# A change to a kernel

A Trainium2 kernel in Tile for eight cores. Each change is traced through the code before it is run; then its result is given, and at the end why.

## The inputs

From the reference program:

~~~python
kernel_name = 'mk_adaln_ffn_d1_seqx_r4_637a3e'
_drawn_inputs = setup_float32
def setup_float32(seed: int=0):
    np.random.seed(seed)
    _w = jnp.asarray
    def _rec_inputs():
        import jax
        import jax.numpy as jnp
        _rk = jax.random.key(0)
        x = -0.000125 + 0.9999 * jax.random.normal(jax.random.fold_in(_rk, 1), (32, 64, 256), jnp.float32)
        _lenS = 64 - jax.random.randint(jax.random.fold_in(_rk, 7), (32,), 0, max(1, 64 // 4) + 1, jnp.int32)
        _lenS2 = 64 - jax.random.randint(jax.random.fold_in(_rk, 8), (32,), 0, max(1, 64 // 4) + 1, jnp.int32)
        cond_1024 = jax.random.uniform(jax.random.fold_in(_rk, 11), (32, 256), jnp.float32, 0.0, 0.999927)
        return (x, cond_1024)
    x, cond_1024 = _rec_inputs()
    def _L0_cond_setup():
        import jax, jax.numpy as jnp
        import numpy as np
        DT = 0.001
        key = jax.random.key(0)
        k1, k2 = jax.random.split(key)
        inputs = jax.random.normal(k1, (16, 512, 256), dtype=jnp.float32)
        initial_state = jax.random.uniform(k2, (16, 256), dtype=jnp.float32)
        return {'inputs': inputs, 'initial_state': initial_state}
    _L0_cond_all = _L0_cond_setup()
    _L0_cond_in = {k: v for k, v in _L0_cond_all.items() if k in ()}
    del _L0_cond_all
    def _L0_ffn_setup():
        import jax, jax.numpy as jnp
        import numpy as np
        HID, FFN, E, K = (256, 1024, 8, 2)
        CAP_FACTOR = 1.25
        key = jax.random.key(0)
        k1, k2, k3, k4 = jax.random.split(key, 4)
        B, T = (4, 512)
        x = jax.random.normal(k1, (B, T, HID), dtype=jnp.float32)
        router_w = jax.random.normal(k2, (E, HID), dtype=jnp.float32) * 0.02
        w1 = jax.random.normal(k3, (E, HID, FFN), dtype=jnp.float32) * 0.02
        w2 = jax.random.normal(k4, (E, FFN, HID), dtype=jnp.float32) * 0.02
        return {'x': x, 'router_w': router_w, 'w1': w1, 'w2': w2}
    _L0_ffn_all = _L0_ffn_setup()
    _L0_ffn_in = {k: v for k, v in _L0_ffn_all.items() if k in ('router_w', 'w1', 'w2')}
    del _L0_ffn_all
    return {'x': x, 'cond_1024': cond_1024, 'L0_ffn_router_w': _L0_ffn_in['router_w'], 'L0_ffn_w1': _L0_ffn_in['w1'], 'L0_ffn_w2': _L0_ffn_in['w2']}
def setup_float32(seed=0):
    import zlib
    import numpy as np
    out = dict(_drawn_inputs(seed))
    spreads = {}
    factors = {}
    for name, (base, spread) in spreads.items():
        noise = np.random.default_rng([zlib.crc32(name.encode()), seed]).standard_normal(out[name].shape)
        drawn = base * np.exp(spread * noise) if base else spread * noise
        out[name] = jnp.asarray(drawn.astype(out[name].dtype))
    for name, factor in factors.items():
        out[name] = (out[name] * factor).astype(out[name].dtype)
    return out
def setup_inputs():
    return {k: jnp.asarray(v).astype(jnp.bfloat16) for k, v in setup_float32(0).items()}
~~~

## The kernel

This version passes the check below.

~~~python
import numpy as np
import ml_dtypes
import concourse.bass as bass
from concourse import mybir
from concourse.kernels.custom_comms import mesh
BF = mybir.dt.bfloat16
F32 = mybir.dt.float32
I32 = mybir.dt.int32
I8 = mybir.dt.int8
U32 = mybir.dt.uint32
ALU = mybir.AluOpType
ACT = mybir.ActivationFunctionType
AX = mybir.AxisListType
R = 8
J = 16
H = 256
F = 1024
CAP = 640
BIG = 2.0**100
EARLY = 64
OFF = 256
FIX = float(2**24)
RATE = float(np.float32(0.001)) * FIX
G = [list(range(R))]
def input_shard_spec():
    eight = ("core_a", "core_b", "hbm")
    return {
        "x": (eight, None, None),
        "cond_1024": (eight, None),
        "L0_ffn_w1": (eight, None, None),
        "L0_ffn_w2": (eight, None, None),
    }
def _bf(a):
    return np.ascontiguousarray(a.astype(ml_dtypes.bfloat16))
def _tables():
    p = np.arange(128)
    ident = np.eye(128)
    upper = p[:, None] <= p[None, :]
    iota_e = np.tile(np.arange(8), (128, 2))
    iota_j = np.tile(np.arange(1, J + 1) - OFF, (128, 8))
    mine = p[:, None] // J == np.arange(8)[None, :]
    before = p[None, :8] < p[:, None] // J
    token = np.stack([p + 1, p + 129], 1)
    return _bf(np.concatenate([upper - OFF * ident, iota_e, iota_j, mine, before, token], 1))
def kernel(tc, ins, outs):
    nc = tc.nc
    x, cond, rw = ins["x"], ins["cond_1024"], ins["L0_ffn_router_w"]
    w1, w2 = ins["L0_ffn_w1"], ins["L0_ffn_w2"]
    out = outs[0]
    ov = out.rearrange("(s g b) t h -> (b t) s g h", s=R, g=2)
    V, A, P, T, S = nc.vector, nc.scalar, nc.gpsimd, nc.tensor, nc.sync
    tables = _tables()
    t1 = nc.inline_tensor(tables, name="t1")
    with tc.sbuf_pool(name="sb", bufs=1) as sb, tc.psum_pool(name="ps", bufs=8) as ps:
        def bank(shape, dtype, name):
            return ps.tile(shape, dtype, name=name, tag="bank")
        xs = sb.tile([128, 2, H], BF, name="xs")
        c1 = sb.tile([128, tables.shape[1]], BF, name="c1")
        one = sb.tile([128, 128], BF, name="one")
        cr = sb.tile([128, H], BF, name="cr")
        w1s = sb.tile([128, 2, F], BF, name="w1s")
        w2s = sb.tile([128, 8, H], BF, name="w2s")
        cd = sb.tile([128, H], BF, name="cd")
        tri = sb.tile([128, 65], BF, name="tri")
        ind = sb.tile([128, 2, 65], BF, name="ind")
        ident = [sb.tile([128, 128], BF, name=f"ident{i}") for i in range(2)]
        rwts = sb.tile([128, 2, 2, 10], BF, name="rwt")
        rwt = [rwts[:, i] for i in range(2)]
        void = sb.tile([128, 10], BF, name="eight")
        toks = sb.tile([128, 9], F32, name="toks")
        A.preload_act_table(ACT.Gelu)
        V.memset(cd[:], 0.0)
        V.memset(cr[:], 0.0)
        V.memset(one[:], 1.0)
        S.dma_start(out=xs[:], in_=x.rearrange("(g b) t h -> (b t) g h", b=2))
        for b in range(2):
            S.dma_start(out=cd[b * 64 : b * 64 + 4], in_=cond[:, :])
        S.dma_start(out=cr[0:R], in_=rw[:, :])
        S.dma_start(out=c1[:], in_=t1[:])
        third = ((0, 3), (3, 6), (6, 8))
        for a, b in third:
            S.dma_start(out=w1s[:, :, a * 128 : b * 128], in_=w1[0, :, a * 128 : b * 128].rearrange("(k p) f -> p k f", p=128))
        for a, b in third:
            S.dma_start(out=w2s[:, a:b], in_=w2[0, a * 128 : b * 128].rearrange("(k p) h -> p k h", p=128))
        V.memset(tri[:], 1.0)
        V.memset(toks[:], 0.0)
        V.memset(ind[:], 1000.0)
        for i in range(2):
            V.memset(ident[i][:], 1.0 - 2 * i)
            V.memset(rwt[i], (2 * i - 1) * BIG)
        V.memset(void[:, 0:8], 0.0)
        V.memset(void[:, 8:10], BIG / 256)
        def select(t, pattern, base, mult, op):
            P.affine_select(t, t, pattern, op, 0.0, base=base, channel_multiplier=mult)
        half = [slice(b * 64, b * 64 + 64) for b in range(2)]
        for b in range(2):
            select(tri[half[b]], [[1, 65]], -1, -1, ALU.is_ge)
        for b in range(2):
            select(ind[half[b]], [[-2, 2], [0, 65]], -b, 1, ALU.is_equal)
        for i in range(2):
            select(ident[i][:], [[-1, 128]], 0, 1, ALU.is_equal)
        upoff = c1[:, 0:128]
        ones = one[:]
        iota_e = c1[:, 128:144].rearrange("p (k e) -> p k e", k=2)
        iota_j = c1[:, 144:272].rearrange("p (e j) -> p e j", e=8)
        mine = c1[:, 272:280]
        before = c1[:, 280:288]
        token = c1[:, 288:290]
        tokens = sb.tile([128, 256], BF, name="tokens")
        xall = [sb.tile([128, R, H], BF, name=f"xall{g}") for g in range(2)]
        cntr = sb.tile([128, R, 2], BF, name="cntr")
        tokr = sb.tile([128, R, 9], F32, name="tokr")
        info = sb.tile([128, 3], BF, name="info")
        xr = [sb.tile([128, R, J], BF, name=f"xr{k}") for k in range(2)]
        sall = sb.tile([128, R, 256], BF, name="sall")
        pieces = ((0, 1), (1, 1), (2, 1), (3, 2), (5, 2), (7, 1))
        yall = [sb.tile([128, n, H], BF, name=f"yall{s}") for s, n in pieces]
        ysrc = [yall[i][:, s, :] for i, (s0, n) in enumerate(pieces) for s in range(n)]
        o = sb.tile([128, R, 2, H], BF, name="o")
        def expert(xr, early, gates):
            ht = sb.tile([128, 8, 128], BF, name="ht")
            groups = ((0, 2), (2, 2), (4, 2), (6, 1), (7, 1))
            h1 = [bank([128, fs, 128], F32, "h1") for f0, fs in groups]
            def up(i, k):
                f0, fs = groups[i]
                for f in range(fs):
                    fo = (f0 + f) * 128
                    T.matmul(h1[i][:, f, :], lhsT=w1s[:, k, fo : fo + 128], rhs=xr[k][:], start=k == 0 and f == 0, stop=k == 1 and f == fs - 1)
            for i, (f0, fs) in enumerate(groups):
                up(i, 0)
                up(i, 1)
                A.activation(ht[:, f0 : f0 + fs, :], h1[i][:], ACT.Gelu, scale=1000.0)
            early()
            gs = gates()
            ysend = sb.tile([128, H], BF, name="ysend")
            cut = (0, 96, H)
            y = [bank([128, cut[c + 1] - cut[c]], F32, "y") for c in range(2)]
            for f in range(8):
                for c in (1, 0):
                    T.matmul(y[c][:], lhsT=ht[:, f, :], rhs=w2s[:, f, cut[c] : cut[c + 1]], start=f == 0, stop=f == 7)
            A.mul(ysend[:, 0 : cut[1]], y[0][:], gs)
            V.tensor_tensor(out=ysend[:, cut[1] : H], in0=y[1][:], in1=gs.to_broadcast([128, H - cut[1]]), op=ALU.mult)
            return ysend
        def dispatch(stok, d):
            xsend = [sb.tile([128, 8, J], BF, name=f"xsend{k}") for k in range(2)]
            xt = [[bank([128, 4, J], F32, "xt") for h in range(2)] for k in range(2)]
            for g in (1, 0):
                for k in range(2):
                    for h in range(2):
                        T.matmul(xt[k][h][:], lhsT=stok[:, g, k * 128 : (k + 1) * 128], rhs=d[:, g, h * 4 : h * 4 + 4].rearrange("p e j -> p (e j)"), start=g == 1, stop=g == 0)
            for k in range(2):
                A.copy(xsend[k][:, 0:4], xt[k][0][:])
                V.tensor_copy(xsend[k][:, 4:8], xt[k][1][:])
            return xsend
        with tc.manual_schedule(engines={mybir.EngineType.PE, mybir.EngineType.DVE, mybir.EngineType.Activation}):
            with tc.collective(
                replica_groups=G, shared_outs=[xall[0][:], xall[1][:], cntr[:], tokr[:], info[:], xr[0][:], xr[1][:], *(y[:] for y in yall)], sems=3 + len(pieces)
            ) as cc:
                junk = bank([128, 128], F32, "junk")
                def warm(n, columns=128):
                    for _ in range(n):
                        T.matmul(junk[:, 0:columns], lhsT=one[:], rhs=one[:, 0:columns], start=True, stop=True)
                lg = [bank([128, 10], F32, f"lg{g}") for g in range(2)]
                warm(18)
                for g in range(2):
                    T.matmul(lg[g][:], lhsT=one[:], rhs=void[:], start=True, stop=False)
                rx = sb.tile([128, 2, H], BF, name="rx")
                A.activation(rx[:, 1, 128:H], xs[:, 1, 128:H], ACT.Relu)
                for g, w in ((1, 128), (0, H)):
                    V.tensor_scalar(out=rx[:, g, 0:w], in0=xs[:, g, 0:w], scalar1=0.0, scalar2=None, op0=ALU.max)
                cum = [[bank([128, 2, 65], F32, f"cum{g}{b}") for b in range(2)] for g in range(2)]
                for g in (1, 0):
                    for k in range(2):
                        for b in range(2):
                            T.matmul(cum[g][b][:, k], lhsT=rx[half[b], g, k * 128 : (k + 1) * 128], rhs=tri[half[b]], start=k == 0, stop=False)
                    for k in range(2):
                        for b in range(2):
                            T.matmul(cum[g][b][:, k], lhsT=cd[half[b], k * 128 : (k + 1) * 128], rhs=ind[half[b], g], start=False, stop=k == 1)
                warm(0)
                crt = bank([128, 2, 2, R], F32, "crt")
                for k in range(2):
                    for i in range(2):
                        T.matmul(crt[:, i, k, :], lhsT=cr[:, k * 128 : (k + 1) * 128], rhs=ident[i][:, 0:R], start=True, stop=True)
                warm(4)
                sts = [sb.tile([128, 2, 128], BF, name=f"st{g}") for g in range(2)]
                st = sts[0]
                fl = sb.tile([128, 2, 2, 65], BF, name="fl")
                c24 = [sb.tile([128, 2, 2, 65], I32, name=f"c24_{g}") for g in range(2)]
                top = [c[:].bitcast(I8).rearrange("p b k (t q) -> p b k t q", q=4)[:, :, :, :, 3] for c in c24]
                for g in (1, 0):
                    V.tensor_scalar(out=c24[g][:, 1], in0=cum[g][1][:], scalar1=RATE, scalar2=None, op0=ALU.mult)
                    A.mul(c24[g][:, 0], cum[g][0][:], RATE)
                P.tensor_copy(fl[:, 1], top[1][:, 1])
                A.copy(fl[:, 0], top[1][:, 0])
                P.tensor_tensor(
                    out=sts[1][:].rearrange("p k (b t) -> p k b t", b=2), in0=fl[:, :, :, 1:65].rearrange("p b k t -> p k b t"), in1=fl[:, :, :, 0:64].rearrange("p b k t -> p k b t"), op=ALU.subtract
                )
                V.tensor_copy(rwts[:, :, :, 0:8], crt[:])
                fk = sb.tile([128, 65], BF, name="fk")
                A.copy(fk[:], top[0][:, 1, 1])
                for b, ks in ((0, slice(0, 2)), (1, slice(0, 1)), (1, slice(1, 2))):
                    V.tensor_tensor(out=st[:, ks, half[b]], in0=top[0][:, b, ks, 1:65], in1=top[0][:, b, ks, 0:64], op=ALU.subtract)
                cc.remote_dma_broadcast_einops(xall[0][0:EARLY], xs[0:EARLY, 0, :], remote_sem=cc.sems[2], repeat="R p c -> S p R c")
                stok = sb.tile([128, 2, H], BF, name="stok")
                stp = [bank([128, 2, 128], BF, f"stp{g}") for g in range(2)]
                for i in range(2):
                    for k in range(2):
                        for b in (1, 0):
                            T.matmul(lg[1][half[b]], lhsT=fl[:, b, k, 1 - i : 65 - i], rhs=rwt[i][:, k], start=False, stop=i == k == 1)
                for i in range(2):
                    T.matmul(lg[0][half[0]], lhsT=st[:, i, half[0]], rhs=rwt[0][:, i], start=False, stop=i == 1)
                    T.matmul(lg[0][half[1]], lhsT=fk[:, 1 - i : 65 - i], rhs=rwt[i][:, 1], start=False, stop=False)
                T.matmul(lg[0][half[1]], lhsT=st[:, 0, half[1]], rhs=rwt[0][:, 0], start=False, stop=True)
                for g in range(2):
                    for k in range(2):
                        T.transpose(stp[g][:, k, :], sts[g][:, k, :], ident[0][:])
                    warm(1 - g)
                mx = sb.tile([128, 2, 8], F32, name="mx")
                mi = sb.tile([128, 2, 8], U32, name="mi")
                oh = [sb.tile([128, 16], BF, name=f"oh{g}") for g in range(2)]
                oha = [sb.tile([128, 16], BF, name=f"oha{g}") for g in range(2)]
                dm = sb.tile([128, 2, 1], F32, name="dm")
                th = sb.tile([128, 2, 1], F32, name="th")
                gate = sb.tile([128, 2, 2], F32, name="gate")
                og = sb.tile([128, 2, 16], BF, name="og")
                def onehot(out, index):
                    V.tensor_tensor(out=out[:].rearrange("p (k e) -> p k e", k=2), in0=iota_e, in1=index.unsqueeze(2).to_broadcast([128, 2, 8]), op=ALU.is_equal)
                for g in (1, 0):
                    V.max(mx[:, g, :], lg[g][:])
                for g in (1, 0):
                    V.max_index(mi[:, g, :], mx[:, g, :], lg[g][:])
                for g in (1, 0):
                    onehot(oha[g], mi[:, g, 0:2])
                P.tensor_tensor(out=dm[:], in0=mx[:, :, 0:1], in1=mx[:, :, 1:2], op=ALU.subtract)
                for g in range(2):
                    A.copy(stok[:, g], stp[g][:].rearrange("p k h -> p (k h)"))
                A.activation(th[:], dm[:], ACT.Tanh, scale=500.0)
                pos = [bank([128, 8], F32, f"pos{g}") for g in range(2)]
                d = sb.tile([128, 2, 8, J], BF, name="d")
                for g in (1, 0):
                    todo = [(ones, 1, k) for k in range(2) if g == 0] + [(upoff, g, k) for k in range(2)]
                    for i, (m, gg, k) in enumerate(todo):
                        T.matmul(pos[g][:], lhsT=m, rhs=oha[gg][:, k * 8 : k * 8 + 8], start=i == 0, stop=i == len(todo) - 1)
                warm(4)
                for g in (1, 0):
                    V.tensor_tensor(out=d[:, g], in0=iota_j, in1=pos[g][:].unsqueeze(2).to_broadcast([128, 8, J]), op=ALU.is_equal)
                ml = sb.tile([128, 2, 2], U32, name="ml")
                V.tensor_scalar(out=ml[:], in0=mi[:, :, 0:2], scalar1=7, scalar2=None, op0=ALU.bitwise_and)
                for g in range(2):
                    onehot(oh[g], ml[:, g])
                P.tensor_scalar(out=gate[:, :, 0:1], in0=th[:], scalar1=0.5, scalar2=0.5, op0=ALU.mult, op1=ALU.add)
                P.tensor_scalar(out=gate[:, :, 1:2], in0=th[:], scalar1=-0.5, scalar2=0.5, op0=ALU.mult, op1=ALU.add)
                for g in range(2):
                    P.tensor_tensor(
                        out=og[:, g].rearrange("p (k e) -> p k e", k=2), in0=oh[g][:].rearrange("p (k e) -> p k e", k=2), in1=gate[:, g].unsqueeze(2).to_broadcast([128, 2, 8]), op=ALU.mult
                    )
                xsend = dispatch(stok, d)
                for k in range(2):
                    cc.remote_dma_broadcast_einops(xr[k][:], xsend[k][:], remote_sem=cc.sems[(0, 8)[k]], rearrange="R p S j -> S p R j")
                ti = bank([128, 1], F32, "ti")
                for g in range(2):
                    T.matmul(ti[:], lhsT=d[:, g].rearrange("p e j -> p (e j)"), rhs=token[:, g : g + 1], start=g == 0, stop=g == 1)
                pp = bank([128, 2, 16], F32, "pp")
                T.matmul(pp[:, 0, :], lhsT=upoff, rhs=oh[0][:], start=True, stop=True)
                T.matmul(pp[:, 1, :], lhsT=ones, rhs=oh[0][:], start=True, stop=False)
                T.matmul(pp[:, 1, :], lhsT=upoff, rhs=oh[1][:], start=False, stop=True)
                cnt = bank([128, 24], F32, "cnt")
                for g in range(2):
                    T.matmul(cnt[:, 0:16], lhsT=ones, rhs=oh[g][:], start=g == 0, stop=g == 1)
                for i in range(4):
                    T.matmul(cnt[0:1, 16:24], lhsT=ones[:, 0:1], rhs=oha[i // 2][:, i % 2 * 8 : i % 2 * 8 + 8], start=i == 0, stop=i == 3)
                A.copy(toks[:, 0:1], ti[:])
                cnts = sb.tile([128, 16], BF, name="cnts")
                V.tensor_copy(cnts[:].rearrange("p (e k) -> p e k", k=2), cnt[:, 0:16].rearrange("p (k e) -> p e k", k=2))
                V.tensor_scalar(out=toks[0:1, 1:9], in0=cnt[0:1, 16:24], scalar1=float(J), scalar2=None, op0=ALU.is_gt)
                cc.remote_dma_broadcast_einops(cntr[:], cnts[:].rearrange("p (e k) -> p e k", k=2), remote_sem=cc.sems[1], rearrange="R p S k -> S p R k")
                cc.remote_dma_broadcast_einops(tokr[:], toks[:], remote_sem=cc.sems[1], repeat="R p c -> S p R c")
                pk = sb.tile([128, 2, 16], BF, name="pk")
                for g in range(2):
                    V.scalar_tensor_tensor(out=pk[:, g], in0=pp[:, g], scalar=float(OFF), in1=oh[g][:], op0=ALU.add, op1=ALU.mult)
                tk = bank([128, 2, 128], F32, "tk")
                for g in range(2):
                    for i in range(3 + g):
                        T.matmul(tk[:, g], lhsT=ones, rhs=ones if i else upoff, start=i == 0, stop=i == 2 + g)
                A.copy(tokens[:], tk[:].rearrange("p g t -> p (g t)"))
                warm(1)
                inf = bank([128, 3, 8], F32, "inf")
                parts = [[og[:, g, k * 8 : k * 8 + 8] for g in range(2) for k in range(2)]] + [[pk[:, g, k * 8 : k * 8 + 8] for g in range(2)] for k in range(2)]
                for c, part in enumerate(parts):
                    for i, p in enumerate(part):
                        T.matmul(inf[:, c, :], lhsT=d[:, i * 2 // len(part)].rearrange("p e j -> p (e j)"), rhs=p, start=i == 0, stop=i == len(part) - 1)
                infm = sb.tile([128, 3, 8], F32, name="infm")
                V.tensor_tensor(out=infm[:], in0=inf[:], in1=mine.unsqueeze(1).to_broadcast([128, 3, 8]), op=ALU.mult)
                infs = sb.tile([128, 3, 1], BF, name="infs")
                with nc.allow_low_precision("one of the eight terms is not zero"):
                    V.reduce_sum(out=infs[:], in_=infm[:], axis=AX.X)
                cc.remote_dma_broadcast_einops(xall[0][EARLY:128], xs[EARLY:128, 0, :], remote_sem=cc.sems[2], repeat="R p c -> S p R c")
                cc.remote_dma_broadcast_einops(info[:], infs[:].rearrange("p c o -> p (c o)"), remote_sem=cc.sems[2], rearrange="R (S j) c -> S (R j) c", sizes={"j": J})
                cc.remote_dma_broadcast_einops(xall[1][:], xs[:, 1, :], remote_sem=cc.sems[3], repeat="R p c -> S p R c")
                for k in range(2):
                    cc.wait_inc(cc.sems[(0, 8)[k]], 16, acquire=[xr[k][:]])
                cc.wait_inc(cc.sems[1], 32, acquire=[cntr[:], tokr[:]])
                cc.wait_inc(cc.sems[2], 48, acquire=[info[:], xall[0][:]])
                rem = sb.tile([128, 2], F32, name="rem")
                def scatter(r):
                    V.tensor_scalar(out=sall[:, r], in0=tokens[:], scalar1=tokr[:, r, 0:1], scalar2=None, op0=ALU.is_equal)
                def room():
                    offr = sb.tile([128, 2, R], F32, name="offr")
                    off = sb.tile([128, 2, 1], F32, name="off")
                    V.tensor_tensor(out=offr[:], in0=cntr[:].rearrange("p r k -> p k r"), in1=before.unsqueeze(1).to_broadcast([128, 2, R]), op=ALU.mult)
                    V.reduce_sum(out=off[:], in_=offr[:], axis=AX.X)
                    V.tensor_scalar(out=rem[:], in0=off[:].rearrange("p k o -> p (k o)"), scalar1=-1.0, scalar2=float(CAP), op0=ALU.mult, op1=ALU.add)
                    V.tensor_scalar(out=rem[:], in0=rem[:], scalar1=0.0, scalar2=None, op0=ALU.max)
                    scatter(0)
                def gates():
                    fit = sb.tile([128, 2], F32, name="fit")
                    V.tensor_tensor(out=fit[:], in0=info[:, 1:3], in1=rem[:], op=ALU.is_le)
                    gs = sb.tile([128, 1], F32, name="gs")
                    V.scalar_tensor_tensor(out=gs[:], in0=fit[:, 0:1], scalar=fit[:, 1:2], in1=info[:, 0:1], op0=ALU.mult, op1=ALU.mult)
                    scatter(1)
                    return gs[:]
                flag = sb.tile([1, 1], I32, name="flag")
                ysend = expert(xr, room, gates)
                for r in range(2, R):
                    scatter(r)
                for i, (s0, n) in enumerate(pieces):
                    cc.remote_dma_broadcast_einops(
                        yall[i][:], ysend[s0 * J : (s0 + n) * J, :], remote_sem=cc.sems[min(3 + i, 7)], repeat="R (s j) h -> S (R j) s h", sizes={"j": J}
                    )
                cc.wait_inc(cc.sems[3], 32, acquire=[yall[0][:], xall[1][:]])
                for i in (1, 2, 3):
                    cc.wait_inc(cc.sems[3 + i], 16, acquire=[yall[i][:]])
                cc.wait_inc(cc.sems[7], 32, acquire=[yall[4][:], yall[5][:]])
            po = [[bank([128, n, H], F32, "po") for g in range(2)] for s0, n in pieces]
            def residual(i):
                s0, n = pieces[i]
                T.matmul(po[i][0][:], lhsT=ident[0][:], rhs=xall[0][:, s0 : s0 + n], start=True, stop=False)
            for i in range(4):
                residual(i)
            for i, (s0, n) in enumerate(pieces):
                for g in (1, 0):
                    for s in range(s0, s0 + n):
                        T.matmul(po[i][g][:, s - s0], lhsT=sall[:, s, g * 128 : (g + 1) * 128], rhs=ysrc[s], start=g == 1, stop=g == 1 or s == s0 + n - 1)
                if i in (3, 4):
                    residual(i + 1)
                V.tensor_tensor(out=o[:, s0 : s0 + n, 1], in0=po[i][1][:], in1=xall[1][:, s0 : s0 + n], op=ALU.add)
                if i == 4:
                    with nc.allow_low_precision("a sum of up to 64 ones, in an integer"):
                        V.reduce_sum(out=flag[:], in_=tokr[0:1, :, 1:9], axis=AX.XY)
                A.copy(o[:, s0 : s0 + n, 0], po[i][0][:])
                S.dma_start(out=ov[:, s0 : s0 + n], in_=o[:, s0 : s0 + n])
            full = nc.values_load(flag[0:1, 0:1], min_val=0, max_val=64)
        with tc.If(full > 0):
            stall = sb.tile([128, R, 2, 2, 128], BF, name="stall")
            stmine = sb.tile([128, 2, 2, 128], BF, name="stmine")
            for g in range(2):
                V.tensor_copy(stmine[:, g], sts[g][:])
            mesh.tile_mesh_allgather_device(
                tc,
                stall[:].rearrange("p r g k t -> p r (g k t)"),
                stmine[:].rearrange("p g k t -> p (g k t)"),
                "R p f -> S p R f",
                replica_groups=G,
            )
            facts = sb.tile([128, 8, 2, 3], BF, name="facts")
            for g in range(2):
                V.tensor_tensor(out=facts[:, :, g, 0], in0=og[:, g, 0:8], in1=og[:, g, 8:16], op=ALU.add)
                for k in range(2):
                    V.tensor_copy(facts[:, :, g, 1 + k], pk[:, g, k * 8 : k * 8 + 8])
            factr = sb.tile([128, R, 2, 3], BF, name="factr")
            mesh.tile_mesh_alltoall_device(
                tc, factr[:].rearrange("p r g c -> p r (g c)"), facts[:].rearrange("p e g c -> p e (g c)"), replica_groups=G
            )
            run = sb.tile([128, R, 2], F32, name="run")
            V.memset(run[:, 0], float(CAP))
            for r in range(1, R):
                V.tensor_tensor(out=run[:, r], in0=run[:, r - 1], in1=cntr[:, r - 1], op=ALU.subtract)
            V.tensor_scalar(out=run[:], in0=run[:], scalar1=0.0, scalar2=None, op0=ALU.max)
            ga = sb.tile([128, R, 2], F32, name="ga")
            ok = sb.tile([128, R, 2, 2], F32, name="ok")
            V.tensor_tensor(out=ok[:], in0=factr[:, :, :, 1:3], in1=run[:].unsqueeze(2).to_broadcast([128, R, 2, 2]), op=ALU.is_le)
            V.tensor_tensor(out=ga[:], in0=ok[:, :, :, 0], in1=ok[:, :, :, 1], op=ALU.mult)
            V.tensor_tensor(out=ga[:], in0=ga[:], in1=factr[:, :, :, 0], op=ALU.mult)
            part = sb.tile([128, R, 2, H], BF, name="part")
            with tc.For_i(0, R, 2) as r0:
                hq = sb.tile([128, 8, 2, 2, 128], BF, name="hq")
                for f in range(8):
                    hp = bank([128, 2, 2, 128], F32, "hp")
                    for k in range(2):
                        T.matmul(hp[:], lhsT=w1s[:, k, f * 128 : f * 128 + 128], rhs=stall[:, bass.ds(r0, 2), :, k], start=k == 0, stop=k == 1)
                    A.activation(hq[:, f], hp[:], ACT.Gelu, scale=1000.0)
                for r in range(2):
                    for g in range(2):
                        yp = bank([128, H], F32, "yp")
                        for f in range(8):
                            T.matmul(yp[:], lhsT=hq[:, f, r, g], rhs=w2s[:, f], start=f == 0, stop=f == 7)
                        V.tensor_tensor(
                            out=part[:, bass.ds(r0 + r, 1), g], in0=yp[:].unsqueeze(1), in1=ga[:, bass.ds(r0 + r, 1), g : g + 1].to_broadcast([128, 1, H]), op=ALU.mult
                        )
            parts = sb.tile([128, R, 2, H], BF, name="parts")
            mesh.tile_mesh_alltoall_device(
                tc, parts[:].rearrange("p r g h -> p r (g h)"), part[:].rearrange("p r g h -> p r (g h)"), replica_groups=G
            )
            total = sb.tile([128, 2, H], F32, name="total")
            V.reduce_sum(out=total[:], in_=parts[:].rearrange("p r g h -> p g h r"), axis=AX.X)
            osend = sb.tile([128, 2, H], BF, name="osend")
            V.tensor_tensor(out=osend[:], in0=total[:], in1=xs[:], op=ALU.add)
            oall = sb.tile([128, R, 2, H], BF, name="oall")
            mesh.tile_mesh_allgather_device(
                tc, oall[:].rearrange("p r g h -> p r (g h)"), osend[:].rearrange("p g h -> p (g h)"), "R p f -> S p R f", replica_groups=G
            )
            S.dma_start(out=ov, in_=oall[:])
~~~

## The check

Each version is built for the chip and then run in the instruction-level simulator with its race detector on. The run must end, and the outputs must be finite and agree with the reference within bounds. A version can fail by a data race, a semaphore race, a deadlock, NaN or inf, wrong values, a read of memory that it has not written, or a refusal by the build. The simulator fills memory that was never written with NaN and refuses most reads of bytes that still belong to an earlier tile. Tile gives a tile its slot at its first write; tiles of one tag take their slots in the order in which the code first writes them, while other ready work may be reordered; a deadlock over slots is found when the kernel is built.

## Change 1, to the kernel above

~~~diff
--- before.py
+++ after.py
@@ -69,16 +69,16 @@
         void = sb.tile([128, 10], BF, name="eight")
         toks = sb.tile([128, 9], F32, name="toks")
         A.preload_act_table(ACT.Gelu)
+        V.memset(one[:], 1.0)
         V.memset(cd[:], 0.0)
         V.memset(cr[:], 0.0)
-        V.memset(one[:], 1.0)
         S.dma_start(out=xs[:], in_=x.rearrange("(g b) t h -> (b t) g h", b=2))
-        for b in range(2):
-            S.dma_start(out=cd[b * 64 : b * 64 + 4], in_=cond[:, :])
+        S.dma_start(out=cd[:].rearrange("(b p) h -> b p h", b=2)[:, 0:4], in_=cond[:, :].unsqueeze(0).to_broadcast([2, 4, H]))
         S.dma_start(out=cr[0:R], in_=rw[:, :])
-        S.dma_start(out=c1[:], in_=t1[:])
         third = ((0, 3), (3, 6), (6, 8))
         for a, b in third:
+            if a == 3:
+                S.dma_start(out=c1[:], in_=t1[:])
             S.dma_start(out=w1s[:, :, a * 128 : b * 128], in_=w1[0, :, a * 128 : b * 128].rearrange("(k p) f -> p k f", p=128))
         for a, b in third:
             S.dma_start(out=w2s[:, a:b], in_=w2[0, a * 128 : b * 128].rearrange("(k p) h -> p k h", p=128))
~~~

### Trace

1. The diff, in order.
   - Hunk a: `V.memset(one[:], 1.0)` moves ahead of the memsets of `cd` and `cr`; same engine, same tiles.
   - Hunk b: two DMAs from `cond` into `cd[0:4]` and `cd[64:68]` become one DMA. Its destination is `cd[:].rearrange("(b p) h -> b p h", b=2)[:, 0:4]`, its source `cond[:, :].unsqueeze(0).to_broadcast([2, 4, H])`.
   - Hunk c: the DMA of `t1` into `c1` moves from before the `w1s` loop to inside it, ahead of the trip with a == 3.

2. Hunk a. `one` is written once by VectorE and read by `warm` and the `ones` matmuls. `cd` and `cr` are still cleared before their DMAs in program order, so Tile records the write-after-write edges. The three memsets touch separate tiles in a pool with bufs=1 and distinct names, so no slot is shared. This makes `one` ready earlier.

3. Hunk c. `third = ((0, 3), (3, 6), (6, 8))`. Trip 1 has a=0 and loads `w1s[:, :, 0:384]`; trip 2 has a=3, issues `c1`, then loads columns 384:768; trip 3 has a=6 and loads 768:1024. The `c1` DMA is therefore issued exactly once. Its readers are `upoff`, `iota_e`, `iota_j`, `mine`, `before` and `token`, slices formed after the loop. The first read is `onehot(oha[g], ...)`, traced far later, so the read-after-write edge exists. The slice expressions themselves read nothing.

4. Hunk b, the shapes. `cd` is [128, 256]. The rearrange with b=2 gives p=64, shape [2, 64, 256]; slicing `[:, 0:4]` gives [2, 4, 256]. On the source side `cond` is sharded eight ways on dim 0 of 32, so a core holds [4, 256]; unsqueeze gives [1, 4, 256], and the broadcast gives [2, 4, 256]. Shapes agree: 2048 elements each side. The source repeats in DRAM with step 0, which the Trainium skill allows for a source. The destination names each element once.

5. Hunk b, the destination pattern. In flat terms with row 256, the pattern is [[64*256, 2], [256, 4], [1, 256]]. Dim 0 steps 64 partitions and dim 1 steps one whole partition. Does the DMA reach partitions 0..3 and 64..67? The Trainium skill's DMA page lists an SBUF-side pattern whose non-leading dim steps whole partitions: it builds and runs, but the partition comes from dim 0 only and later steps run inside that partition's row. The example there is `(k p) f -> p k f`; here the leading dim is also a partition step and the second is another. By that rule, partition 0 would receive four rows of 256 bf16 laid end to end, 512 bytes apart, and likewise partition 64. Only row 0 would land inside `cd`; rows 1..3 would land in 1536 bytes after `cd` in partitions 0 and 64.

6. What follows if the rule is modelled. `cd[1:4]` and `cd[65:68]` keep the memset's zero, so three of four condition rows drop out of `T.matmul(cum[g][b][:, k], lhsT=cd[half[b], ...], rhs=ind[half[b], g], ...)`. `ind` marks row p = 2g+b with 1000 at every column, so g=0, b=0 uses row 0 and the other three use rows 1, 2, 3. Those batches would lose the initial state, with routing and activations shifted: finite wrong values. The stray bytes would also hit neighbouring tiles, with no dependency tracked.

7. Does the simulator follow that reading, or the flat one? The passing code has SBUF-side operands such as `rearrange="R (S j) c -> S (R j) c"`, but these go through the collective helper, whose lowering is left out, so they decide nothing. Plain `S.dma_start` destinations in the passing kernel all keep partitions in dim 0: `xs[:]`, `cd[b * 64 : b * 64 + 4]`, `w2s[:, a:b]`. The printed lines show no split of a partition dim on a plain DMA. Under a flat reading the eight rows land where the original put them, and the version is right. The skill states the mis-addressing as measured on the chip and says such a pattern builds; it exempts only a destination walked through a DGE shape register, which nothing here shows.

8. Ordering for hunk b under the flat reading: the DMA follows `V.memset(cd[:], 0.0)`, and the reads by TensorE come later; Tile tracks both by the tile. The covering range from partition 0 to 67 could only add edges. No race appears there.

9. Weighing. Hunks a and c close on issue count and on traced read edges. Hunk b carries the risk: the destination's second dim steps partitions, which the cited rule says lands in the wrong bytes. The forecast is wrong values from missing condition rows, with a pass possible if addressing is flat.

Verdict before the run: it gives wrong values (chance of passing: 42 in 100).

### Result

The version read memory that it had not written, or went out of bounds.

~~~text
concourse.bass_interp.WorkerFailure: Worker process crashed during simulation: 1 (exit code 1), 2 (exit code 1), 3 (exit code 1), 5 (exit code 1), 6 (exit code 1), 7 (exit code 1), 8 (exit code 1)
Worker 1 raised ValueError: cd_106: access pattern [[16384, 2], [1, 1024]] at element offset 0, with 2-byte elements, spans bytes [0, 2048) of each partition, counted from the tensor's first byte there, but the tensor's bytes there are [0, 512). On trn2 a run past the end does not wrap into the next partition: it lands on whatever is allocated after the tensor in the same one. Keep the access inside the tensor, or allocate one tensor that covers the whole range
(The other workers' errors are in this exception's `raised`, and on stderr.)
~~~

## Trying a fix

Step 5 found this fault: the destination's second dim steps partitions. The message's [[16384, 2], [1, 1024]] is that pattern with 4 rows of 256 merged, 2048 bytes per partition against the 512 of `cd`. A repair must keep partitions in dim 0 alone, so the halves need one DMA each.

~~~diff
--- before.py
+++ after.py
@@ -74,5 +74,6 @@
         V.memset(cr[:], 0.0)
         S.dma_start(out=xs[:], in_=x.rearrange("(g b) t h -> (b t) g h", b=2))
-        S.dma_start(out=cd[:].rearrange("(b p) h -> b p h", b=2)[:, 0:4], in_=cond[:, :].unsqueeze(0).to_broadcast([2, 4, H]))
+        for b in range(2):
+            S.dma_start(out=cd[b * 64 : b * 64 + 4], in_=cond[:, :])
         S.dma_start(out=cr[0:R], in_=rw[:, :])
         third = ((0, 3), (3, 6), (6, 8))
~~~

Each DMA now writes four consecutive partitions, 0 to 3 or 64 to 67, with 512 bytes in each, so nothing runs past `cd` and all condition rows land. The earlier memset of `one` and the later load of `c1` stay, and their edges are tracked by tile. The remaining risk is a second fault hidden behind the crash, such as a changed DMA order exposing a race; the untouched readers make that unlikely. Chance of passing: 95 in 100.

The patched version passed the check.

The run bears out that the bad access is gone; the patched version was not run on a chip. The fault is cured, with no order added. The single `cond` DMA is given up. "so the halves need one DMA each" is stricter than the rule: one DMA over all of `cd`, stepping single partitions in dim 0, would keep to it too, and `ind` is zero in the rows that the halves do not use. The moves of `one` and `c1` passed together, not separately.

## Why change 1 failed

An SBUF operand of a DMA takes its partitions from dim 0 alone, and each later dim runs on inside the partition, so the later dims together have to stay within the tile's row. A destination walked through a DGE shape register is exempt; the refusal shows that this one was not treated as such. The Trainium skill's DMA page gives this as measured on trn2, where the excess lands on whatever follows the tensor there. Before the change, `cd[b * 64 : b * 64 + 4]` stepped single partitions in dim 0, one row in each.

The trace in hindsight. Step 5 found the cause. The error came in steps 6 and 9, which turned it into "finite wrong values". They assumed that the simulator would carry out the stray writes and that the run would reach its outputs. The result's wording puts an access out of bounds beside a read of unwritten memory, and such an access is refused when the DMA is simulated, before any output is compared.

Step 7 then treated a flat reading as open, which left the chance of passing at 42, although the DMA page gives the mis-addressing as measured on trn2.

Step 5's "here the leading dim is also a partition step and the second is another" is sound: the rule covers any non-leading dim that steps partitions. Steps 2 and 3 hold as well: the patched version keeps both moves and passes.

To carry over. When two DMAs into an SBUF tile are folded into one by splitting its partition dim, write out the [step, count] pairs: if the dims after dim 0 together reach past the tile's bytes per partition, as they do when one of them steps a whole row, expect a refusal before any wrong value.
